# Output-store tracking in the FFN phase: one completion semaphore per output buffer parity

A Trainium2 kernel in raw Bass, reviewed for correctness before it was run.

## The reference

~~~python
import numpy as np
import jax
import jax.numpy as jnp
def _softmax(x, axis=-1):
    return jax.nn.softmax(x, axis=axis)
def _gelu(x):
    return jax.nn.gelu(x, approximate=True)
def _silu(x):
    return jax.nn.silu(x)
def _sigmoid(x):
    return jax.nn.sigmoid(x)
def _layernorm(x, axis=-1, eps=1e-05):
    m = jnp.mean(x, axis=axis, keepdims=True)
    v = jnp.var(x, axis=axis, keepdims=True)
    return (x - m) / jnp.sqrt(v + eps)
def _scatter_add(tgt, idx, src, axis=0):
    return tgt.at[idx].add(src)
def _segment_sum(src, seg, n):
    return jax.ops.segment_sum(src, seg, n)
kernel_name = 'mk_seq_postln_d1_jaxref_r8_7d66d2'
def setup_inputs(seed: int=0):
    np.random.seed(seed)
    _w = jnp.asarray
    def _L0_attn_setup():
        import jax, jax.numpy as jnp
        import numpy as np
        from jax import lax
        D_MODEL = 256
        D_STATE = 64
        D_CONV = 4
        EXPAND = 2
        HEADDIM = 64
        D_INNER = D_MODEL * EXPAND
        NHEADS = D_INNER // HEADDIM
        CONV_DIM = D_INNER + 2 * D_STATE
        D_IN_PROJ = 2 * D_INNER + 2 * D_STATE + NHEADS
        NUM_EXPERTS = 8
        TOP_K = 2
        D_FF = 4 * D_MODEL
        BATCH = 2
        SEQ = 64
        EPS = 1e-06
        def rmsnorm(x, w):
            return x * lax.rsqrt(jnp.mean(x * x, axis=-1, keepdims=True) + EPS) * w
        def silu(x):
            return x * jax.nn.sigmoid(x)
        def mamba2(x, in_proj_w, conv_w, conv_b, dt_bias, A_log, Dp, ssm_norm_w, out_proj_w):
            Bsz, L, _ = x.shape
            zxbcdt = x @ in_proj_w.T
            z, xBC, dt = jnp.split(zxbcdt, [D_INNER, D_INNER + CONV_DIM], axis=-1)
            xBC = lax.conv_general_dilated(xBC.transpose(0, 2, 1), conv_w[:, None, :], (1,), [(D_CONV - 1, 0)], feature_group_count=CONV_DIM)
            xBC = silu((xBC + conv_b[None, :, None]).transpose(0, 2, 1))
            xs, Bm, Cm = jnp.split(xBC, [D_INNER, D_INNER + D_STATE], axis=-1)
            dt = jax.nn.softplus(dt + dt_bias)
            A = -jnp.exp(A_log)
            xh = xs.reshape(Bsz, L, NHEADS, HEADDIM)
            def step(h, inp):
                dt_t, x_t, B_t, C_t = inp
                dA = jnp.exp(dt_t * A)
                h = h * dA[:, :, None, None] + dt_t[:, :, None, None] * x_t[..., None] * B_t[:, None, None, :]
                y = jnp.einsum('bhpn,bn->bhp', h, C_t)
                return (h, y)
            h0 = jnp.zeros((Bsz, NHEADS, HEADDIM, D_STATE), x.dtype)
            _, ys = lax.scan(step, h0, (dt.transpose(1, 0, 2), xh.transpose(1, 0, 2, 3), Bm.transpose(1, 0, 2), Cm.transpose(1, 0, 2)))
            y = ys.transpose(1, 0, 2, 3) + Dp[None, None, :, None] * xh
            y = y.reshape(Bsz, L, D_INNER)
            y = rmsnorm(y * silu(z), ssm_norm_w)
            return y @ out_proj_w.T
        def moe(x, gate_w, w1, w2):
            T = x.shape[0] * x.shape[1]
            xf = x.reshape(T, D_MODEL)
            logits = xf @ gate_w.T
            vals, idx = lax.top_k(logits, TOP_K)
            wts = jax.nn.softmax(vals, axis=-1)
            combine = jnp.sum(jax.nn.one_hot(idx, NUM_EXPERTS, dtype=x.dtype) * wts[..., None], axis=1)
            h = silu(jnp.einsum('td,efd->tef', xf, w1))
            eo = jnp.einsum('tef,edf->ted', h, w2)
            out = jnp.einsum('ted,te->td', eo, combine)
            probs = jax.nn.softmax(logits, axis=-1)
            lb = NUM_EXPERTS * jnp.sum(jnp.mean(probs, axis=0) ** 2)
            return (out.reshape(x.shape), lb)
        def safety(x, sp1_w, sp1_b, sp2_w, sp2_b, harm_w, harm_b, unc_w, unc_b, tox_w, tox_b):
            f = silu(x @ sp1_w.T + sp1_b) @ sp2_w.T + sp2_b
            harm = f @ harm_w.T + harm_b
            unc = jax.nn.sigmoid(f @ unc_w.T + unc_b)[..., 0]
            tox = jax.nn.sigmoid(f @ tox_w.T + tox_b)[..., 0]
            hs = jax.nn.sigmoid(harm)
            return (hs.max(-1), jnp.argmax(hs, -1), unc, tox, harm)
        def _reference_tuple_inner(x, in_proj_w, conv_w, conv_b, dt_bias, A_log, D, ssm_norm_w, out_proj_w, norm_mamba_w, norm_moe_w, gate_w, w1, w2, sp1_w, sp1_b, sp2_w, sp2_b, harm_w, harm_b, unc_w, unc_b, tox_w, tox_b):
            residual = x
            h = rmsnorm(x, norm_mamba_w)
            h = mamba2(h, in_proj_w, conv_w, conv_b, dt_bias, A_log, D, ssm_norm_w, out_proj_w) + residual
            x_moe, lb_loss = moe(rmsnorm(h, norm_moe_w), gate_w, w1, w2)
            h = h + x_moe
            risk_vals, risk_idx, unc, tox, harm = safety(h, sp1_w, sp1_b, sp2_w, sp2_b, harm_w, harm_b, unc_w, unc_b, tox_w, tox_b)
            return (h, risk_vals, risk_idx, unc, tox, harm, lb_loss)
        ks = jax.random.split(jax.random.key(seed), 24)
        s = 0.02
        n = lambda k, shape, sc=s: jax.random.normal(k, shape, jnp.float32) * sc
        return {'x': jax.random.normal(ks[0], (BATCH, SEQ, D_MODEL), jnp.float32), 'in_proj_w': n(ks[1], (D_IN_PROJ, D_MODEL)), 'conv_w': n(ks[2], (CONV_DIM, D_CONV), 0.1), 'conv_b': n(ks[3], (CONV_DIM,), 0.01), 'dt_bias': n(ks[4], (NHEADS,), 0.1), 'A_log': jnp.log(jax.random.uniform(ks[5], (NHEADS,), jnp.float32, 1.0, 16.0)), 'D': jnp.ones((NHEADS,), jnp.float32), 'ssm_norm_w': jnp.ones((D_INNER,), jnp.float32), 'out_proj_w': n(ks[6], (D_MODEL, D_INNER)), 'norm_mamba_w': jnp.ones((D_MODEL,), jnp.float32), 'norm_moe_w': jnp.ones((D_MODEL,), jnp.float32), 'gate_w': n(ks[7], (NUM_EXPERTS, D_MODEL)), 'w1': n(ks[8], (NUM_EXPERTS, D_FF, D_MODEL)), 'w2': n(ks[9], (NUM_EXPERTS, D_MODEL, D_FF)), 'sp1_w': n(ks[10], (D_MODEL // 2, D_MODEL)), 'sp1_b': jnp.zeros((D_MODEL // 2,), jnp.float32), 'sp2_w': n(ks[11], (128, D_MODEL // 2)), 'sp2_b': jnp.zeros((128,), jnp.float32), 'harm_w': n(ks[12], (5, 128)), 'harm_b': jnp.zeros((5,), jnp.float32), 'unc_w': n(ks[13], (1, 128)), 'unc_b': jnp.zeros((1,), jnp.float32), 'tox_w': n(ks[14], (1, 128)), 'tox_b': jnp.zeros((1,), jnp.float32)}
    _L0_attn_in = _L0_attn_setup()
    def _L0_ffn_setup():
        import jax, jax.numpy as jnp
        import numpy as np
        HIDDEN = 256
        INTER = 1024
        B, S = (4, 128)
        def _qmatmul(x, w_int8, scale):
            y = jnp.einsum('bsh,ho->bso', x, w_int8.astype(x.dtype))
            return y * scale
        key = jax.random.key(seed)
        ks = jax.random.split(key, 7)
        x = jax.random.normal(ks[0], (B, S, HIDDEN), dtype=jnp.float32)
        w_gate = jax.random.randint(ks[1], (HIDDEN, INTER), -128, 128, dtype=jnp.int32).astype(jnp.int8)
        w_up = jax.random.randint(ks[2], (HIDDEN, INTER), -128, 128, dtype=jnp.int32).astype(jnp.int8)
        w_down = jax.random.randint(ks[3], (INTER, HIDDEN), -128, 128, dtype=jnp.int32).astype(jnp.int8)
        s_gate = jax.random.uniform(ks[4], (INTER,), dtype=jnp.float32) * 0.02 + 0.001
        s_up = jax.random.uniform(ks[5], (INTER,), dtype=jnp.float32) * 0.02 + 0.001
        s_down = jax.random.uniform(ks[6], (HIDDEN,), dtype=jnp.float32) * 0.02 + 0.001
        return {'x': x, 'w_gate': w_gate, 'w_up': w_up, 'w_down': w_down, 's_gate': s_gate, 's_up': s_up, 's_down': s_down}
    _L0_ffn_in = _L0_ffn_setup()
    _d = {'L0_attn_x': _L0_attn_in['x'], 'L0_attn_in_proj_w': _L0_attn_in['in_proj_w'], 'L0_attn_conv_w': _L0_attn_in['conv_w'], 'L0_attn_conv_b': _L0_attn_in['conv_b'], 'L0_attn_dt_bias': _L0_attn_in['dt_bias'], 'L0_attn_A_log': _L0_attn_in['A_log'], 'L0_attn_D': _L0_attn_in['D'], 'L0_attn_ssm_norm_w': _L0_attn_in['ssm_norm_w'], 'L0_attn_out_proj_w': _L0_attn_in['out_proj_w'], 'L0_attn_norm_mamba_w': _L0_attn_in['norm_mamba_w'], 'L0_attn_norm_moe_w': _L0_attn_in['norm_moe_w'], 'L0_attn_gate_w': _L0_attn_in['gate_w'], 'L0_attn_w1': _L0_attn_in['w1'], 'L0_attn_w2': _L0_attn_in['w2'], 'L0_attn_sp1_w': _L0_attn_in['sp1_w'], 'L0_attn_sp1_b': _L0_attn_in['sp1_b'], 'L0_attn_sp2_w': _L0_attn_in['sp2_w'], 'L0_attn_sp2_b': _L0_attn_in['sp2_b'], 'L0_attn_harm_w': _L0_attn_in['harm_w'], 'L0_attn_harm_b': _L0_attn_in['harm_b'], 'L0_attn_unc_w': _L0_attn_in['unc_w'], 'L0_attn_unc_b': _L0_attn_in['unc_b'], 'L0_attn_tox_w': _L0_attn_in['tox_w'], 'L0_attn_tox_b': _L0_attn_in['tox_b'], 'L0_ffn_w_gate': _L0_ffn_in['w_gate'], 'L0_ffn_w_up': _L0_ffn_in['w_up'], 'L0_ffn_w_down': _L0_ffn_in['w_down'], 'L0_ffn_s_gate': _L0_ffn_in['s_gate'], 'L0_ffn_s_up': _L0_ffn_in['s_up'], 'L0_ffn_s_down': _L0_ffn_in['s_down']}
    _x0 = _d['L0_attn_x']
    _d['L0_attn_x'] = jax.random.normal(jax.random.fold_in(jax.random.key(seed), 1), (4, 1024, 256), dtype=_x0.dtype)
    del _x0
    return _d
def reference(L0_attn_x, L0_attn_in_proj_w, L0_attn_conv_w, L0_attn_conv_b, L0_attn_dt_bias, L0_attn_A_log, L0_attn_D, L0_attn_ssm_norm_w, L0_attn_out_proj_w, L0_attn_norm_mamba_w, L0_attn_norm_moe_w, L0_attn_gate_w, L0_attn_w1, L0_attn_w2, L0_attn_sp1_w, L0_attn_sp1_b, L0_attn_sp2_w, L0_attn_sp2_b, L0_attn_harm_w, L0_attn_harm_b, L0_attn_unc_w, L0_attn_unc_b, L0_attn_tox_w, L0_attn_tox_b, L0_ffn_w_gate, L0_ffn_w_up, L0_ffn_w_down, L0_ffn_s_gate, L0_ffn_s_up, L0_ffn_s_down):
    def _L0_attn_ref(x, in_proj_w, conv_w, conv_b, dt_bias, A_log, D, ssm_norm_w, out_proj_w, norm_mamba_w, norm_moe_w, gate_w, w1, w2, sp1_w, sp1_b, sp2_w, sp2_b, harm_w, harm_b, unc_w, unc_b, tox_w, tox_b):
        import jax, jax.numpy as jnp
        import numpy as np
        from jax import lax
        D_MODEL = 256
        D_STATE = 64
        D_CONV = 4
        EXPAND = 2
        HEADDIM = 64
        D_INNER = D_MODEL * EXPAND
        NHEADS = D_INNER // HEADDIM
        CONV_DIM = D_INNER + 2 * D_STATE
        D_IN_PROJ = 2 * D_INNER + 2 * D_STATE + NHEADS
        NUM_EXPERTS = 8
        TOP_K = 2
        D_FF = 4 * D_MODEL
        BATCH = 2
        SEQ = 64
        EPS = 1e-06
        def rmsnorm(x, w):
            return x * lax.rsqrt(jnp.mean(x * x, axis=-1, keepdims=True) + EPS) * w
        def silu(x):
            return x * jax.nn.sigmoid(x)
        def mamba2(x, in_proj_w, conv_w, conv_b, dt_bias, A_log, Dp, ssm_norm_w, out_proj_w):
            Bsz, L, _ = x.shape
            zxbcdt = x @ in_proj_w.T
            z, xBC, dt = jnp.split(zxbcdt, [D_INNER, D_INNER + CONV_DIM], axis=-1)
            xBC = lax.conv_general_dilated(xBC.transpose(0, 2, 1), conv_w[:, None, :], (1,), [(D_CONV - 1, 0)], feature_group_count=CONV_DIM)
            xBC = silu((xBC + conv_b[None, :, None]).transpose(0, 2, 1))
            xs, Bm, Cm = jnp.split(xBC, [D_INNER, D_INNER + D_STATE], axis=-1)
            dt = jax.nn.softplus(dt + dt_bias)
            A = -jnp.exp(A_log)
            xh = xs.reshape(Bsz, L, NHEADS, HEADDIM)
            def step(h, inp):
                dt_t, x_t, B_t, C_t = inp
                dA = jnp.exp(dt_t * A)
                h = h * dA[:, :, None, None] + dt_t[:, :, None, None] * x_t[..., None] * B_t[:, None, None, :]
                y = jnp.einsum('bhpn,bn->bhp', h, C_t)
                return (h, y)
            h0 = jnp.zeros((Bsz, NHEADS, HEADDIM, D_STATE), x.dtype)
            _, ys = lax.scan(step, h0, (dt.transpose(1, 0, 2), xh.transpose(1, 0, 2, 3), Bm.transpose(1, 0, 2), Cm.transpose(1, 0, 2)))
            y = ys.transpose(1, 0, 2, 3) + Dp[None, None, :, None] * xh
            y = y.reshape(Bsz, L, D_INNER)
            y = rmsnorm(y * silu(z), ssm_norm_w)
            return y @ out_proj_w.T
        def moe(x, gate_w, w1, w2):
            T = x.shape[0] * x.shape[1]
            xf = x.reshape(T, D_MODEL)
            logits = xf @ gate_w.T
            vals, idx = lax.top_k(logits, TOP_K)
            wts = jax.nn.softmax(vals, axis=-1)
            combine = jnp.sum(jax.nn.one_hot(idx, NUM_EXPERTS, dtype=x.dtype) * wts[..., None], axis=1)
            h = silu(jnp.einsum('td,efd->tef', xf, w1))
            eo = jnp.einsum('tef,edf->ted', h, w2)
            out = jnp.einsum('ted,te->td', eo, combine)
            probs = jax.nn.softmax(logits, axis=-1)
            lb = NUM_EXPERTS * jnp.sum(jnp.mean(probs, axis=0) ** 2)
            return (out.reshape(x.shape), lb)
        def safety(x, sp1_w, sp1_b, sp2_w, sp2_b, harm_w, harm_b, unc_w, unc_b, tox_w, tox_b):
            f = silu(x @ sp1_w.T + sp1_b) @ sp2_w.T + sp2_b
            harm = f @ harm_w.T + harm_b
            unc = jax.nn.sigmoid(f @ unc_w.T + unc_b)[..., 0]
            tox = jax.nn.sigmoid(f @ tox_w.T + tox_b)[..., 0]
            hs = jax.nn.sigmoid(harm)
            return (hs.max(-1), jnp.argmax(hs, -1), unc, tox, harm)
        def _reference_tuple_inner(x, in_proj_w, conv_w, conv_b, dt_bias, A_log, D, ssm_norm_w, out_proj_w, norm_mamba_w, norm_moe_w, gate_w, w1, w2, sp1_w, sp1_b, sp2_w, sp2_b, harm_w, harm_b, unc_w, unc_b, tox_w, tox_b):
            residual = x
            h = rmsnorm(x, norm_mamba_w)
            h = mamba2(h, in_proj_w, conv_w, conv_b, dt_bias, A_log, D, ssm_norm_w, out_proj_w) + residual
            x_moe, lb_loss = moe(rmsnorm(h, norm_moe_w), gate_w, w1, w2)
            h = h + x_moe
            risk_vals, risk_idx, unc, tox, harm = safety(h, sp1_w, sp1_b, sp2_w, sp2_b, harm_w, harm_b, unc_w, unc_b, tox_w, tox_b)
            return (h, risk_vals, risk_idx, unc, tox, harm, lb_loss)
        return _reference_tuple_inner(x, in_proj_w, conv_w, conv_b, dt_bias, A_log, D, ssm_norm_w, out_proj_w, norm_mamba_w, norm_moe_w, gate_w, w1, w2, sp1_w, sp1_b, sp2_w, sp2_b, harm_w, harm_b, unc_w, unc_b, tox_w, tox_b)[0]
    def _L0_ffn_ref(x, w_gate, w_up, w_down, s_gate, s_up, s_down):
        import jax, jax.numpy as jnp
        import numpy as np
        HIDDEN = 256
        INTER = 1024
        B, S = (4, 128)
        def _qmatmul(x, w_int8, scale):
            y = jnp.einsum('bsh,ho->bso', x, w_int8.astype(x.dtype))
            return y * scale
        gate = jax.nn.silu(_qmatmul(x, w_gate, s_gate))
        up = _qmatmul(x, w_up, s_up)
        fuse = gate * up
        return _qmatmul(fuse, w_down, s_down)
    x = L0_attn_x
    x = _layernorm(x + _L0_attn_ref(x, L0_attn_in_proj_w, L0_attn_conv_w, L0_attn_conv_b, L0_attn_dt_bias, L0_attn_A_log, L0_attn_D, L0_attn_ssm_norm_w, L0_attn_out_proj_w, L0_attn_norm_mamba_w, L0_attn_norm_moe_w, L0_attn_gate_w, L0_attn_w1, L0_attn_w2, L0_attn_sp1_w, L0_attn_sp1_b, L0_attn_sp2_w, L0_attn_sp2_b, L0_attn_harm_w, L0_attn_harm_b, L0_attn_unc_w, L0_attn_unc_b, L0_attn_tox_w, L0_attn_tox_b), axis=-1)
    x = _layernorm(x + _L0_ffn_ref(x, L0_ffn_w_gate, L0_ffn_w_up, L0_ffn_w_down, L0_ffn_s_gate, L0_ffn_s_up, L0_ffn_s_down), axis=-1)
    return x
_drawn_inputs = setup_inputs
def setup_inputs(seed=0):
    import zlib
    import numpy as np
    out = dict(_drawn_inputs(seed))
    spreads = {'L0_attn_D': (1.0, 0.2),
     'L0_attn_ssm_norm_w': (1.0, 0.2),
     'L0_attn_norm_mamba_w': (1.0, 0.2),
     'L0_attn_norm_moe_w': (1.0, 0.6),
     'L0_attn_sp1_b': (0.0, 0.1),
     'L0_attn_sp2_b': (0.0, 0.1),
     'L0_attn_harm_b': (0.0, 0.1)}
    factors = {'L0_attn_dt_bias': 200.0, 'L0_attn_A_log': 64.0}
    for name, (base, spread) in spreads.items():
        noise = np.random.default_rng([zlib.crc32(name.encode()), seed]).standard_normal(out[name].shape)
        drawn = base * np.exp(spread * noise) if base else spread * noise
        out[name] = jnp.asarray(drawn.astype(out[name].dtype))
    for name, factor in factors.items():
        out[name] = (out[name] * factor).astype(out[name].dtype)
    return out
~~~

## The kernel before

This version failed with a semaphore race:

~~~text
SemaphoreRace: Activation (I-5910) waits for semaphore $229 f_out_stored >= 16, which can be met by SP (I-5394) (incremented it to 16) and also by SP (I-5396) (incremented it to 32): on hardware the wait may pass after either.
~~~

Parts that the change does not touch are left out, as marked.

~~~python
from contextlib import ExitStack
import concourse.bass as bass
from concourse import mybir
F32 = mybir.dt.float32
F32R = mybir.dt.float32r
I32 = mybir.dt.int32
U32 = mybir.dt.uint32
I8 = mybir.dt.int8
ALU = mybir.AluOpType
ACT = mybir.ActivationFunctionType
AX = mybir.AxisListType
P = 128
D = 256
KD = D // P
B, L = 4, 1024
T = B * L
DI = 512
KI = DI // P
NS = 64
NH = 8
HD = DI // NH
CONV = DI + 2 * NS
KC = CONV // P
TAPS = 4
PROJ = 2 * DI + 2 * NS + NH
COL_X, COL_BC, COL_DT = DI, 2 * DI, 2 * DI + 2 * NS
GT = 512
CH = GT // P
NG = T // GT
NE = 8
FF = 1024
KF = FF // P
ROWS = 256
RT = ROWS // P
REGION = T + ROWS
RMS_EPS = 1e-6
LN_EPS = 1e-5
A_LOG_MAX = 80.0
DECAY_MIN = -1e30
SMALL = 1.0 / 64
SOFT_LINKS = 11
ROUTE_LINKS = 14
SMALL_DMAS = 8 + 2 * CH
TILES = KC + KI
ITEMS, FIRST, PAD_ROW, TABLE = 0, NE + 1, 2 * NE + 2, 3 * NE + 2
# ... lines 46 to 55 left out
FFN_W = 2 * KD * FF + KF * D
MAX_ITEMS = 2 * T // ROWS + NE
LA_T = 4
# ... lines 59 to 76 left out
def mamba_phase(nc, io, dram, cst, routing):
    with ExitStack() as ctx:
        def sb(name, shape, dt=F32):
            return ctx.enter_context(nc.sbuf_tensor(name, shape, dt))
        def sem(name):
            return ctx.enter_context(nc.semaphore(name))
# ... lines 83 to 145 left out
        bank = [ctx.enter_context(nc.psum_tensor(f"bank{i}", [P, 512], F32)) for i in range(8)]
# ... lines 147 to 153 left out
        s = {n: sem(n) for n in (
# ... lines 155 to 160 left out
            "inter_done", "intra_done", "state_done", "state_ready", "yin_ready", "ytok_ready",
            "yt_done", "yd_ready", "yg_ready", "ysq_ready", "out_done", "ms2_ready", "rs2_ready",
            "h1_ready", "xres_ready", "ss3_ready", "ms3_ready", "rs3_ready", "xm_ready", "xmt_done",
            "xmt_ready", "logit_done", "logit_ready", "route_link", "hot_ready", "rank_done",
# ... lines 165 to 204 left out
        def _(pool):
# ... lines 206 to 222 left out
            def tail_norm(q):
                pool.wait_ge(s["ms2_ready"], q + 1)
                nc.gpsimd.tensor_tensor(tail_stat[:, 1:2], tail_stat[:, 0:1], half[:, 0:1], ALU.pow)\
                    .then_inc(s["rs2_ready"], 1)
            def tail_norm3(q):
                pool.wait_ge(s["ms3_ready"], q + 1)
# ... lines 229 to 595 left out
        def _(dve):
# ... lines 597 to 694 left out
            def tail_b(g, j, c, q):
                dve.wait_ge(s["rs2_ready"], q + 1)
                wait(dve, s["ss3_ready"], q)
                stt(h1[:], out_ps, tail_stat[:, 1:2], x_in[:, j, c, :], ALU.mult, ALU.add)\
# ... lines 699 to 854 left out
def expert_phase(nc, io, dram, cst, routing):
    with ExitStack() as ctx:
        def sb(name, shape, dt=F32):
            return ctx.enter_context(nc.sbuf_tensor("e_" + name, shape, dt))
        def sem(name):
            return ctx.enter_context(nc.semaphore("e_" + name))
# ... lines 861 to 877 left out
        bank = [ctx.enter_context(nc.psum_tensor(f"e_bank{i}", [P, 512], F32)) for i in range(7)]
# ... lines 879 to 917 left out
                pool.wait_ge(s["w_in"], 16 * (e + 1))
                passed()
                for n in range(2):
                    t = slice(n * half_w, (n + 1) * half_w)
                    nc.gpsimd.tensor_copy(w_hi[:, par, t], stage[:, t]).then_inc(s["w_split"], 1)
                    pool.wait_ge(s["w_split"], 2 * e + n + 1)
                    nc.gpsimd.tensor_tensor(w_lo[:, par, t], stage[:, t], w_hi[:, par, t].bitcast(F32),
                                            ALU.subtract).then_inc(s["w_ready"], 1)
            def load(e, source):
                pool.wait_ge(s["w_ready"], 2 * e)
                pool.dma_start(stage[:], io["w12"][source]).then_inc(s["w_in"], 16)
            pool.dma_start(stage[:], io["w12"][0]).then_inc(s["w_in"], 16)
            load(1, 1)
            split(1, 1)
            load(2, 2)
            passed.times = NE // 2 - 1
            with pool.Fori(1, NE // 2) as pair:
                for par in range(2):
                    e = 2 * pair + par
                    freed = pool.value_load(table[0:1, bass.ds(FIRST - 1 + e, 1)], min_val=0, max_val=MAX_ITEMS)
                    pool.wait_ge(s["y_done"], freed + 1)
                    split(e, par)
                    if par == 0:
                        load(e + 1, e + 1)
                    else:
                        load(e + 1, pool.snap((e + 1) % NE))
            pool.wait_ge(s["w_in"], 16 * (NE + 1))
            passed.done()
        @block.scalar
        def _(act):
            act.sem_inc(s["y_out"], 1)
            act.sem_inc(s["y_stored"], 16)
            nc.scalar.activation(share[:, 1], gap_all[:], ACT.Exp).then_inc(s["share_exp"], 1)
            def x_parts(i):
                act.wait_ge(s["xt_done"], i + 2)
                for k in range(KD):
                    nc.scalar.activation(x_hi[:, k], xt_ps[:, k * ROWS:(k + 1) * ROWS], ACT.Copy,
                                         scale=moe_w[:, k:k + 1]).then_inc(s["x_hi_ready"], 1)
            act.wait_ge(s["w_in"], 16)
            for n in range(2):
                t = slice(n * half_w, (n + 1) * half_w)
                nc.scalar.activation(w_hi[:, 0, t], stage[:, t], ACT.Copy).then_inc(s["w_split"], 1)
            x_parts(0)
            act.wait_ge(s["zeros_ready"], 1)
            for n in range(T * 2 // ROWS, MAX_ITEMS):
                act.dma_start(dram["back"][n * ROWS:(n + 1) * ROWS, :].rearrange("(r p) d -> p r d", p=P), zeros[:])\
                    .then_inc(s["back_filled"], 16)
            def body(e, par, items, first):
                with act.Fori(0, items) as g:
                    i = first + g
                    for p in range(pairs):
                        act.wait_ge(s["h_done"], pairs * i + p + 1)
                        if p == 0:
                            act.wait_ge(s["y_done"], i + 1)
                        nc.scalar.activation(flat(h_hi[:, 2 * p:2 * p + 2]), h_ps[p][:], ACT.Silu)\
                            .then_inc(s["h_hi_ready"], 1)
                        nc.scalar.activation(h_ps[p][:], h_ps[p][:], ACT.Silu)\
                            .then_inc(s["h_act_ready"], 1)
                    x_parts(i + 1)
                    act.wait_ge(s["y_stored"], 16 * (i + 1))
                    act.wait_ge(s["y_done"], i + 2)
                    for r in range(RT):
                        nc.scalar.activation(y_rows[:, r, :], y_ps[r][:, 0:D], ACT.Copy).then_inc(s["y_out"], 1)
                    act.wait_ge(s["y_out"], RT * (i + 1) + 1)
                    act.wait_ge(s["back_filled"], 16 * (MAX_ITEMS - T * 2 // ROWS))
                    at = nc.s_assert_within(i, 0, MAX_ITEMS - 1, skip_runtime_bounds_check_because=
                                            "two rows a token and each expert's last item padded: 39 items at most")
                    act.dma_start(dram["back"][bass.ds(at * ROWS, ROWS), :]
                                  .rearrange("(r p) d -> p r d", p=P), y_rows[:]).then_inc(s["y_stored"], 16)
            experts(act, body)
            total = act.value_load(table[0:1, FIRST + NE:FIRST + NE + 1], min_val=0, max_val=MAX_ITEMS)
            act.wait_ge(s["y_stored"], 16 * (total + 1))
            nc.scalar.activation(y_rows[:, 0, 0:1], y_rows[:, 0, 1:2], ACT.Copy)
        @block.tensor
        def _(pe):
            passed = Pass(pe, s["pe_passed"])
            passed.times = NE // 2
            pe.sem_inc(s["xt_done"], 1)
            pe.sem_inc(s["y_done"], 1)
            mm = nc.tensor.matmul
            def transposes(i):
                pe.wait_ge(s["x_in"], 16 * (i + 1))
                for k in range(KD):
                    for r in range(RT):
                        t = nc.tensor.transpose(xt_ps[:, k * ROWS + r * P:k * ROWS + (r + 1) * P],
                                                x_rows[:, r, k * P:(k + 1) * P], ident[:])
                t.then_inc(s["xt_done"], 1)
            transposes(0)
            def body(e, par, items, first):
                pe.wait_ge(s["w_ready"], 2 * (e + 1))
                passed()
                w1h = w_hi[:, par, 0:W1].rearrange("p (k f) -> p k f", k=KD)
                w1l = w_lo[:, par, 0:W1].rearrange("p (k f) -> p k f", k=KD)
                w2h = w_hi[:, par, W1:].rearrange("p (k d) -> p k d", k=KF)
                w2l = w_lo[:, par, W1:].rearrange("p (k d) -> p k d", k=KF)
                with pe.Fori(0, items) as g:
                    i = first + g
                    pe.wait_ge(s["x_lo_ready"], KD * (i + 1))
                    for p in range(pairs):
                        pe.wait_ge(s["h_lo_ready"], pairs * i + 1)
                        for n in range(2):
                            f = 2 * p + n
                            out = h_ps[p][:, n * ROWS:(n + 1) * ROWS]
                            for k in range(KD):
                                t = slice(f * P, (f + 1) * P)
                                mm(out, w1h[:, k, t], x_hi[:, k], start=k == 0, stop=False)
                                mm(out, w1h[:, k, t], x_lo[:, k], start=False, stop=False)
                                r = mm(out, w1l[:, k, t], x_hi[:, k], start=False, stop=k == KD - 1)
                        r.then_inc(s["h_done"], 1)
                    transposes(i + 1)
                    pe.wait_ge(s["y_out"], RT * i + 1)
                    order = [(r, p) for r in range(RT) for p in range(pairs - 1)] + [(r, pairs - 1) for r in range(RT)]
                    for r, p in order:
                        pe.wait_ge(s["h_lo_ready"], pairs * i + p + 2)
                        for k in (2 * p, 2 * p + 1):
                            t = slice(r * P, (r + 1) * P)
                            out = y_ps[r][:, 0:D]
                            mm(out, h_hi[:, k, t], w2h[:, k], start=k == 0, stop=False)
                            mm(out, h_hi[:, k, t], w2l[:, k], start=False, stop=False)
                            m = mm(out, h_lo[:, k, t], w2h[:, k], start=False, stop=k == KF - 1)
                    m.then_inc(s["y_done"], 1)
            experts(pe, body)
            passed.done()
        @block.vector
        def _(dve):
            tt, stt, ts = nc.vector.tensor_tensor, nc.vector.scalar_tensor_tensor, nc.vector.tensor_scalar
            dve.sem_inc(s["h_lo_ready"], 1)
            dve.wait_ge(s["share_exp"], 1)
            link = Link(dve, s["share_link"], 0)
            link(ts(share[:, 0], share[:, 1], 1.0, None, ALU.add))
            link(nc.vector.reciprocal(share[:, 0], share[:, 0]))
            link(tt(share[:, 1], share[:, 1], share[:, 0], ALU.mult))
            rows = routing["rows"]
            for e in range(1, NE):
                link(ts(moved[:], rows[:], float(e * REGION), routing["step"][:, e - 1:e], ALU.is_ge, ALU.mult))
                link(tt(shift[:], shift[:], moved[:], ALU.add) if e > 1 else nc.vector.tensor_copy(shift[:], moved[:]))
            tt(routing["back_rows"][:], rows[:], shift[:], ALU.add).then_inc(s["ffn_ready"], 1)
            for n in range(2):
                t = slice(n * half_w, (n + 1) * half_w)
                dve.wait_ge(s["w_split"], n + 1)
                tt(w_lo[:, 0, t], stage[:, t], w_hi[:, 0, t].bitcast(F32), ALU.subtract).then_inc(s["w_ready"], 1)
            def x_parts(i):
                dve.wait_ge(s["x_hi_ready"], KD * (i + 1))
                for k in range(KD):
                    stt(x_lo[:, k], xt_ps[:, k * ROWS:(k + 1) * ROWS], moe_w[:, k:k + 1], x_hi[:, k].bitcast(F32),
                        ALU.mult, ALU.subtract).then_inc(s["x_lo_ready"], 1)
            x_parts(0)
            dve.wait_ge(s["w8_in"], 16)
            nc.vector.tensor_copy(cst["ffn_w"][:], w8[:]).then_inc(s["ffn_ready"], 1)
            def body(e, par, items, first):
                with dve.Fori(0, items) as g:
                    i = first + g
                    dve.wait_ge(s["y_done"], i + 1)
                    for p in range(pairs):
                        n = pairs * i + p
                        dve.wait_ge(s["h_hi_ready"], n + 1)
                        dve.wait_ge(s["h_act_ready"], n + 1)
                        tt(flat(h_lo[:, 2 * p:2 * p + 2]), h_ps[p][:],
                           flat(h_hi[:, 2 * p:2 * p + 2]).bitcast(F32), ALU.subtract).then_inc(s["h_lo_ready"], 1)
                    x_parts(i + 1)
            experts(dve, body)
def zeros_dram_view(dram):
    return dram["sent"][0:ROWS, :].rearrange("(r p) d -> p r d", p=P)
def ffn_phase(nc, io, dram, cst, routing, out):
    with ExitStack() as ctx:
        def sb(name, shape, dt=F32):
            return ctx.enter_context(nc.sbuf_tensor("f_" + name, shape, dt))
        def sem(name):
            return ctx.enter_context(nc.semaphore("f_" + name))
        ident, half, w = cst["ident"], cst["half"], cst["ffn_w"]
        wg = w[:, 0:KD * FF].rearrange("p (k f) -> p k f", k=KD)
        wu = w[:, KD * FF:2 * KD * FF].rearrange("p (k f) -> p k f", k=KD)
        wd = w[:, 2 * KD * FF:].rearrange("p (k d) -> p k d", k=KF)
        s_gu = sb("s_gu", [P, 2, KF])
        s_down = sb("s_down", [P, D])
        back = sb("back", [P, 2, CH, 2, D])
        res = sb("res", [P, 2, CH, D])
        mixed = sb("mixed", [P, CH, D])
        bn = sb("bn", [P, 2, CH, 6])
        mv = sb("mv", [P, CH, 2])
        norm = sb("norm", [P, 3, CH])
        x1 = sb("x1", [P, X1_BUFS, CH, D])
        x_hi = sb("x_hi", [P, 2, KD, GT], F32R)
        x_lo = sb("x_lo", [P, 2, KD, GT], F32R)
        gate = sb("gate", [P, 2, GT])
        fused = sb("fused", [P, FUSED, GT])
        f_hi = sb("f_hi", [P, 2, KF, GT], F32R)
        f_lo = sb("f_lo", [P, 2, KF, GT], F32R)
        y = sb("y", [P, 2, CH, D])
        mv2 = sb("mv2", [P, CH, 2])
        norm2 = sb("norm2", [P, 3, CH])
        out_t = sb("out_t", [P, 2, CH, D])
        rows, share = routing["back_rows"], routing["share"]
        bank = [ctx.enter_context(nc.psum_tensor(f"f_bank{i}", [P, 512], F32)) for i in range(8)]
        gate_ps, up_ps, xt_ps, down_ps = bank[0:2], bank[2:4], bank[4:6], bank[6:8]
        s = {n: sem(n) for n in (
            "scales_in", "back_in0", "back_in1", "res_in0", "res_in1", "mixed_one", "mixed_both",
            "mix_stats", "mix_moments", "var_ready", "rs_ready", "shift_ready", "x1_ready",
            "xt_done", "x_hi_ready", "x_lo_ready", "gate_done", "up_done", "gate_ready", "fused_ready",
            "f_hi_ready", "f_lo_ready", "down_done", "y_scaled", "y_ready", "y_stats", "y_moments",
            "var2_ready", "rs2_ready", "shift2_ready", "out_ready", "out_stored")}
        block = ctx.enter_context(nc.Block())
        @block.sync
        def _(sp):
            def fetch(g):
                if g >= 2:
                    sp.wait_ge(s["mixed_one"], g - 1)
                sp.dma_start(res[:, g % 2], dram["x_res"][g]).then_inc(s[f"res_in{g % 2}"], 16)
            def store(g):
                sp.wait_ge(s["out_ready"], g + 1)
                sp.dma_start(out[g], out_t[:, g % 2]).then_inc(s["out_stored"], 16)
            fetch(0)
            fetch(1)
            sp.dma_start(s_gu[:], io["s_gu"]).then_inc(s["scales_in"], 16)
            sp.dma_start(s_down[:], io["s_down"].partition_broadcast(P)).then_inc(s["scales_in"], 16)
            for g in range(2, NG):
                fetch(g)
            for g in range(NG):
                store(g)
            sp.wait_ge(s["out_stored"], 16 * NG)
        @block.gpsimd
        def _(pool):
            def gather(g):
                if g >= 2:
                    pool.wait_ge(s["mixed_both"], g - 1)
                for n in range(2 * CH):
                    at = 2 * CH * g + n
                    nc.gpsimd.indirect_dma_start(
                        out=back[:, g % 2, n // 2, n % 2, :], out_offset=None, in_=dram["back"],
                        in_offset=bass.IndirectOffsetOnAxis(ap=rows[:, at:at + 1], axis=0))\
                        .then_inc(s[f"back_in{g % 2}"], 16)
            def deviation(g, tile, ready, done):
                pool.wait_ge(s[ready], g + 1)
                nc.gpsimd.tensor_tensor(tile[:, 1], tile[:, 0], half[:], ALU.pow).then_inc(s[done], 1)
            gather(0)
            gather(1)
            deviation(0, norm, "var_ready", "rs_ready")
            for g in range(NG + 2):
                if g + 1 < NG:
                    deviation(g + 1, norm, "var_ready", "rs_ready")
                if g >= 2:
                    deviation(g - 2, norm2, "var2_ready", "rs2_ready")
                if g + 2 < NG:
                    gather(g + 2)
        @block.scalar
        def _(act):
            act.wait_ge(s["scales_in"], 32)
            def normalize(to, x, tile, done):
                for c in range(CH):
                    i = nc.scalar.activation(to[:, c], x[:, c], ACT.Identity, bias=tile[:, 2, c:c + 1],
                                             scale=tile[:, 1, c:c + 1])
                i.then_inc(s[done], 1)
            def scale1(g):
                act.wait_ge(s["shift_ready"], g + 1)
                if g >= X1_BUFS:
                    act.wait_ge(s["y_ready"], g - X1_BUFS + 1)
                normalize(x1[:, g % X1_BUFS], mixed, norm, "x1_ready")
            def scale2(g):
                act.wait_ge(s["shift2_ready"], g + 1)
                if g >= 2:
                    act.wait_ge(s["out_stored"], 16 * (g - 1))
                normalize(out_t[:, g % 2], y[:, g % 2], norm2, "out_ready")
            def x_parts(g):
                for k in range(KD):
                    act.wait_ge(s["xt_done"], KD * g + k + 1)
                    nc.scalar.activation(x_hi[:, g % 2, k], xt_ps[k][:], ACT.Copy).then_inc(s["x_hi_ready"], 1)
            def part(n):
                act.wait_ge(s["fused_ready"], n + 1)
                nc.scalar.activation(f_hi[:, n // KF % 2, n % KF], fused[:, n % FUSED], ACT.Copy)\
                    .then_inc(s["f_hi_ready"], 1)
            scale1(0)
            x_parts(0)
            for n in range(NG * KF):
                g, f = divmod(n, KF)
                act.wait_ge(s["gate_done"], n + 1)
                if n >= 2:
                    act.wait_ge(s["fused_ready"], n - 1)
                nc.scalar.activation(gate[:, f % 2], gate_ps[f % 2][:], ACT.Silu, scale=s_gu[:, 0, f:f + 1])\
                    .then_inc(s["gate_ready"], 1)
                if n:
                    part(n - 1)
                if f == 3 and g + 1 < NG:
                    scale1(g + 1)
                if f == 6 and g + 1 < NG:
                    x_parts(g + 1)
                if f == 7 and g >= 2:
                    scale2(g - 2)
            part(NG * KF - 1)
            scale2(NG - 2)
            scale2(NG - 1)
        @block.tensor
        def _(pe):
            mm = nc.tensor.matmul
            def transposes(g):
                pe.wait_ge(s["x1_ready"], g + 1)
                if g:
                    pe.wait_ge(s["x_lo_ready"], KD * g)
                for k in range(KD):
                    for c in range(CH):
                        i = nc.tensor.transpose(xt_ps[k][:, c * P:(c + 1) * P],
                                                x1[:, g % X1_BUFS, c, k * P:(k + 1) * P], ident[:])
                    i.then_inc(s["xt_done"], 1)
            def unit(g, f):
                n = KF * g + f
                t = slice(f * P, (f + 1) * P)
                if f == 0:
                    pe.wait_ge(s["x_lo_ready"], KD * (g + 1))
                for w_t, ps, done, freed in ((wg, gate_ps, "gate_done", "gate_ready"),
                                             (wu, up_ps, "up_done", "fused_ready")):
                    if n >= 2:
                        pe.wait_ge(s[freed], n - 1)
                    for k in range(KD):
                        mm(ps[f % 2][:], w_t[:, k, t], x_hi[:, g % 2, k], start=k == 0, stop=False)
                        i = mm(ps[f % 2][:], w_t[:, k, t], x_lo[:, g % 2, k], start=False, stop=k == KD - 1)
                    i.then_inc(s[done], 1)
            def down(g, f):
                c = f // 2
                o = down_ps[c // 2][:, (c % 2) * D:(c % 2 + 1) * D]
                if g and f % 4 == 0:
                    pe.wait_ge(s["y_scaled"], 2 * (g - 1) + f // 4 + 1)
                for k in range(KF // 2 * (f % 2), KF // 2 * (f % 2 + 1)):
                    if c == 0:
                        pe.wait_ge(s["f_lo_ready"], KF * g + k + 1)
                    t = slice(c * P, (c + 1) * P)
                    mm(o, f_hi[:, g % 2, k, t], wd[:, k], start=k == 0, stop=False)
                    i = mm(o, f_lo[:, g % 2, k, t], wd[:, k], start=False, stop=k == KF - 1)
                if f % 2:
                    i.then_inc(s["down_done"], 1)
            transposes(0)
            for g in range(NG):
                for f in range(KF):
                    unit(g, f)
                    if g:
                        down(g - 1, f)
                    if f == 4 and g + 1 < NG:
                        transposes(g + 1)
            for f in range(KF):
                down(NG - 1, f)
        @block.vector
        def _(dve):
            tt, stt, ts = nc.vector.tensor_tensor, nc.vector.scalar_tensor_tensor, nc.vector.tensor_scalar
            dve.wait_ge(s["scales_in"], 32)
            def mix_first(g):
                dve.wait_ge(s[f"back_in{g % 2}"], 16 * 2 * CH * (g // 2 + 1))
                dve.wait_ge(s[f"res_in{g % 2}"], 16 * (g // 2 + 1))
                if g:
                    dve.wait_ge(s["x1_ready"], g)
                for c in range(CH):
                    i = stt(mixed[:, c], back[:, g % 2, c, 0], share[:, 0, CH * g + c:CH * g + c + 1],
                            res[:, g % 2, c], ALU.mult, ALU.add)
                i.then_inc(s["mixed_one"], 1)
            def mix_second(g):
                dve.wait_ge(s["mixed_one"], g + 1)
                for c in range(CH):
                    i = stt(mixed[:, c], back[:, g % 2, c, 1], share[:, 1, CH * g + c:CH * g + c + 1],
                            mixed[:, c], ALU.mult, ALU.add)
                i.then_inc(s["mixed_both"], 1)
            def stats(g, n, x, ready, done):
                dve.wait_ge(s[ready], g + 1)
                for c in range(CH):
                    i = nc.vector.bn_stats(bn[:, n, c], x[:, c])
                i.then_inc(s[done], 1)
            def moments(g, n, to, tile, stated, aggregated, done):
                dve.wait_ge(s[stated], g + 1)
                for c in range(CH):
                    i = nc.vector.bn_aggr(to[:, c], bn[:, n, c])
                i.then_inc(s[aggregated], 1)
                dve.wait_ge(s[aggregated], g + 1)
                ts(tile[:, 0], to[:, :, 1], LN_EPS, None, ALU.add).then_inc(s[done], 1)
            def shift(g, to, tile, ready, done):
                dve.wait_ge(s[ready], g + 1)
                stt(tile[:, 2], to[:, :, 0], -1.0, tile[:, 1], ALU.mult, ALU.mult).then_inc(s[done], 1)
            def mix_moments(g):
                moments(g, 0, mv, norm, "mix_stats", "mix_moments", "var_ready")
            def mix_shift(g):
                shift(g, mv, norm, "rs_ready", "shift_ready")
            def y_moments(g):
                moments(g, 1, mv2, norm2, "y_stats", "y_moments", "var2_ready")
            def y_shift(g):
                shift(g, mv2, norm2, "rs2_ready", "shift2_ready")
            def scale_down(g, n):
                dve.wait_ge(s["down_done"], CH * g + 2 * n + 2)
                if g >= 2:
                    dve.wait_ge(s["out_ready"], g - 1)
                tt(y[:, g % 2, 2 * n:2 * n + 2], down_ps[n][:].rearrange("p (c d) -> p c d", c=2),
                   bcast(s_down[:], 1, 2), ALU.mult).then_inc(s["y_scaled"], 1)
            def add_x1(g):
                dve.wait_ge(s["y_scaled"], 2 * g + 2)
                tt(y[:, g % 2], y[:, g % 2], x1[:, g % X1_BUFS], ALU.add).then_inc(s["y_ready"], 1)
            def x_parts(g):
                for k in range(KD):
                    dve.wait_ge(s["x_hi_ready"], KD * g + k + 1)
                    tt(x_lo[:, g % 2, k], xt_ps[k][:], x_hi[:, g % 2, k].bitcast(F32), ALU.subtract)\
                        .then_inc(s["x_lo_ready"], 1)
            def fuse(n):
                f = n % KF
                dve.wait_ge(s["up_done"], n + 1)
                dve.wait_ge(s["gate_ready"], n + 1)
                if n >= FUSED:
                    dve.wait_ge(s["f_lo_ready"], n - FUSED + 1)
                stt(fused[:, n % FUSED], up_ps[f % 2][:], s_gu[:, 1, f:f + 1], gate[:, f % 2], ALU.mult, ALU.mult)\
                    .then_inc(s["fused_ready"], 1)
            def part(n):
                g, f = divmod(n, KF)
                dve.wait_ge(s["f_hi_ready"], n + 1)
                tt(f_lo[:, g % 2, f], fused[:, n % FUSED], f_hi[:, g % 2, f].bitcast(F32), ALU.subtract)\
                    .then_inc(s["f_lo_ready"], 1)
            def between(g, f):
                if f == 0:
                    if g >= 2:
                        scale_down(g - 2, 1)
                    if g + 1 < NG:
                        mix_moments(g + 1)
                if f == 1 and g >= 2:
                    add_x1(g - 2)
                if f == 2:
                    if g + 1 < NG:
                        mix_shift(g + 1)
                    if g >= 2:
                        stats(g - 2, 1, y[:, g % 2], "y_ready", "y_stats")
                if f == 3 and g >= 2:
                    y_moments(g - 2)
                if f == 4:
                    if 1 <= g <= NG:
                        scale_down(g - 1, 0)
                    if g + 2 < NG:
                        mix_first(g + 2)
                if f == 5:
                    if g >= 2:
                        y_shift(g - 2)
                    if g + 2 < NG:
                        mix_second(g + 2)
                if f == 6 and g + 1 < NG:
                    x_parts(g + 1)
                if f == 7 and g + 2 < NG:
                    stats(g + 2, 0, mixed, "mixed_both", "mix_stats")
            mix_first(0)
            mix_second(0)
            stats(0, 0, mixed, "mixed_both", "mix_stats")
            mix_moments(0)
            mix_shift(0)
            mix_first(1)
            mix_second(1)
            stats(1, 0, mixed, "mixed_both", "mix_stats")
            x_parts(0)
            for n in range(NG * KF):
                fuse(n)
                if n:
                    part(n - 1)
                between(*divmod(n, KF))
            part(NG * KF - 1)
            for g in (NG, NG + 1):
                for f in range(KF):
                    between(g, f)
def build(nc, io, out):
    dram = {
        "sent": nc.dram_tensor("sent_rows", [NE * REGION, D], F32, kind="Internal").ap(),
        "back": nc.dram_tensor("back_rows", [MAX_ITEMS * ROWS, D], F32, kind="Internal").ap(),
        "x_res": nc.dram_tensor("x_res_dram", [NG, P, CH, D], F32, kind="Internal").ap(),
    }
    with ExitStack() as ctx:
        def sb(name, shape, dt=F32):
            return ctx.enter_context(nc.sbuf_tensor(name, shape, dt))
# ... lines 1381 to 1392 left out
        cst["started"] = ctx.enter_context(nc.semaphore("constants_ready"))
        with nc.semaphore("filled") as filled, nc.Block() as block:
# ... lines 1395 to 1413 left out
def kernel(**inputs):
# ... lines 1415 to 1444 left out
    io = {n[3:]: nc.dram_tensor(n, a.shape, mybir.dt.from_np(a.dtype), kind="ExternalInput").ap()
          for n, a in arrays.items()}
    out = nc.dram_tensor("out", [NG, P, CH, D], F32, kind="ExternalOutput").ap()
# ... lines 1448 to 1452 left out
~~~

## The change

The FFN phase double-buffers its output tile `out_t`, and the scalar engine must not refill a half until the store from it has landed. Two stores can be in flight, so the single counter `out_stored` is split into `out_stored0` and `out_stored1`, indexed by `g % 2` like `res_in0/1` and `back_in0/1`. Each wait then has only one outstanding DMA that can meet it. The closing waits on SP are split the same way.

~~~diff
--- before.py
+++ after.py
@@ -1114,9 +1114,9 @@
             "scales_in", "back_in0", "back_in1", "res_in0", "res_in1", "mixed_one", "mixed_both",
             "mix_stats", "mix_moments", "var_ready", "rs_ready", "shift_ready", "x1_ready",
             "xt_done", "x_hi_ready", "x_lo_ready", "gate_done", "up_done", "gate_ready", "fused_ready",
             "f_hi_ready", "f_lo_ready", "down_done", "y_scaled", "y_ready", "y_stats", "y_moments",
-            "var2_ready", "rs2_ready", "shift2_ready", "out_ready", "out_stored")}
+            "var2_ready", "rs2_ready", "shift2_ready", "out_ready", "out_stored0", "out_stored1")}
         block = ctx.enter_context(nc.Block())
         @block.sync
         def _(sp):
             def fetch(g):
@@ -1124,18 +1124,19 @@
                     sp.wait_ge(s["mixed_one"], g - 1)
                 sp.dma_start(res[:, g % 2], dram["x_res"][g]).then_inc(s[f"res_in{g % 2}"], 16)
             def store(g):
                 sp.wait_ge(s["out_ready"], g + 1)
-                sp.dma_start(out[g], out_t[:, g % 2]).then_inc(s["out_stored"], 16)
+                sp.dma_start(out[g], out_t[:, g % 2]).then_inc(s[f"out_stored{g % 2}"], 16)
             fetch(0)
             fetch(1)
             sp.dma_start(s_gu[:], io["s_gu"]).then_inc(s["scales_in"], 16)
             sp.dma_start(s_down[:], io["s_down"].partition_broadcast(P)).then_inc(s["scales_in"], 16)
             for g in range(2, NG):
                 fetch(g)
             for g in range(NG):
                 store(g)
-            sp.wait_ge(s["out_stored"], 16 * NG)
+            sp.wait_ge(s["out_stored0"], 16 * (NG // 2))
+            sp.wait_ge(s["out_stored1"], 16 * (NG // 2))
         @block.gpsimd
         def _(pool):
             def gather(g):
                 if g >= 2:
@@ -1174,9 +1175,9 @@
                 normalize(x1[:, g % X1_BUFS], mixed, norm, "x1_ready")
             def scale2(g):
                 act.wait_ge(s["shift2_ready"], g + 1)
                 if g >= 2:
-                    act.wait_ge(s["out_stored"], 16 * (g - 1))
+                    act.wait_ge(s[f"out_stored{g % 2}"], 16 * (g // 2))
                 normalize(out_t[:, g % 2], y[:, g % 2], norm2, "out_ready")
             def x_parts(g):
                 for k in range(KD):
                     act.wait_ge(s["xt_done"], KD * g + k + 1)
~~~

## The check

The check is the build for the chip, then a run in the instruction-level simulator with its race detector on. The run must end, and the outputs must be finite and agree with the reference within bounds. The ways it can end:

A. it passes
B. a data race: two accesses to the same memory (SBUF, PSUM or DRAM) that nothing orders, a PSUM bank conflict among them
C. a semaphore race: a wait that different increments can meet, or an increment or clear that is not ordered with a wait and can change what the wait sees
D. deadlock or hang: instructions wait on each other for ever, whether the build finds the cycle, the simulator stops, or the run times out
E. NaN or inf turns up in an output or on the way
F. wrong values: finite, but they differ from the reference by more than the check allows
G. a read of memory that was never written or still holds another tile's data, or an access out of bounds
H. the build refuses the kernel: no space, an operand or instruction that the hardware rules do not allow, or a check of the builder such as low-precision accumulation
I. the chip stops the program with an error

## The review, before the run

**The changed semaphores.** NG is 4096/512 = 8.
- `scale2(g)` waits for `out_stored{g%2} >= 16*(g//2)`. For g=2 that is 16 (store 0), for g=6 it is 48 (stores 0, 2, 4), and for g=7 it is 48 (stores 1, 3, 5).
- `store(g)` waits for `out_ready >= g + 1`, which `scale2(g)` sets after its own wait. The next increment on that parity is therefore ordered behind the wait, and the reported ambiguity is gone.
- Each parity gets four stores, so the final waits for `16 * (NG // 2)` = 64 are exact.
- No reference to the old key remains in `ffn_phase`. One more semaphore after $229 should fit within 256.

**Deadlock.** SP issues every fetch before `store(0)`. The last, `fetch(7)`, needs `mixed_one >= 6`, from `mix_first(5)` at DVE slot (3,4). ACT first needs store 0 in `scale2(2)` at (4,7). There is no cycle.

**Other DMA semaphores.** `scales_in` is waited on at its full total of 32. `back_in` is waited on at 128 per group, and the next gather on that parity follows `mixed_both`. `res_in` has one fetch outstanding per parity. All are safe.

**PSUM.** `gate_ps` and `up_ps` are released by `gate_ready` and `fused_ready` at n-1. `xt_ps` is released by `x_lo_ready`. `down_ps` is released by `y_scaled`, and each bank's two column groups run one after the other. All are safe.

**SBUF buffers.**
- `mixed` and `norm`: `mix_first(g)` waits for `x1_ready >= g`, so everything it leads to follows `scale1(g-1)`. Safe.
- `x1`: guarded by `y_ready`. Safe.
- `fused`: guarded by `f_lo_ready`. Safe.
- `f_hi`, `f_lo`, `x_hi`, `x_lo`: ordered by in-order PE completion seen through `gate_done` or `up_done`. Safe.
- `y`: `scale_down(g)` waits for `out_ready >= g - 1`, so `scale2(g-2)` has finished with that half. Safe.

**`norm2` is the doubtful one.** It has a single buffer. `scale2(g)` on ACT reads `tile[:, 1, c:c+1]` and `tile[:, 2, c:c+1]`. For the next group, Pool overwrites `tile[:, 1]` in `deviation(g+1, norm2, ...)`, and DVE overwrites `tile[:, 2]` in `y_shift(g+1)`. No explicit wait says that `scale2(g)` has finished.

In the steady loop the order is indirect. `y_moments(g+1)` runs at DVE slot (g+3,3). The `fuse` there waits for a `gate_ready` that ACT issues after `scale2(g)` at (g+2,7). The pair g=5 and 6 is covered by the last `part(NG * KF - 1)`, whose `f_hi_ready >= 64` comes from ACT after `scale2(5)`.

The last pair, g=6 and 7, has no such link:
- ACT ends with `part(63)`, `scale2(6)`, `scale2(7)`. `scale2(6)` starts after `y_shift(6)` at DVE slot (8,5) and after store 4.
- DVE continues with `scale_down(7, 1)`, waiting for `down_done >= 32` and `out_ready >= 6`. The value 6 means `scale2(5)`; `scale2(6)` would be 7.
- `add_x1(7)`, `stats(7)` and `y_moments(7)` wait only on DVE's own semaphores. `var2_ready` then reaches 8.
- Pool's `deviation(7, norm2, "var2_ready", "rs2_ready")` waits only for that 8 and writes `norm2[:, 1]`.
- PE's `down(7, *)` waits on `y_scaled` and `f_lo_ready`, so it adds no path from `scale2(6)`.

Pool's write to `norm2[:, 1]` and ACT's read in `scale2(6)` are therefore unordered. So are DVE's `y_shift(7)` write to `norm2[:, 2]` and the same ACT instructions. The usual timing probably lets ACT finish first, so values could be right, but a detector working on ordering should object. The earlier report stopped at a wait on value 16, which is `scale2(2)` at ACT slot (4,7), so this tail may not have been judged yet.

**Numerics.** Activations are split into high and low float32r parts, and int8 weights need no second part. The variance has epsilon added before `pow`. Nothing here looks likely to break the bounds.

The place deserving least trust is `norm2` across `scale2(6)` and `deviation(7)`.

A 0.21, B 0.66, C 0.05, D 0.01, E 0.01, F 0.03, G 0.01, H 0.02, I 0.00

Forecast: B

## The result

The version failed with a data race.

~~~text
RaceCondition: Single-core race (core 0)
WRITE(f_norm2) without proper synchronization with prior op READ(f_norm2) which is Activation instruction #1073, but this WRITE is only synchronized with Activation instructions through #1072.
Prior Instruction I-6077 : ACT Activation wait:S[f_out_stored0]>=48 out=[dt.float32@f_out_t_set:[[2048, 128], [1, 256]]] in=[dt.float32@f_y_set:[[2048, 128], [1, 256]], dt.float32@f_norm2_set+8:[[12, 128], [1, 1]], dt.float32@f_norm2_set+4:[[12, 128], [1, 1]], 0] func=ActivationFunctionType.Identity 
Current Instruction I-5642 :  PL TensorTensor wait:S[f_var2_ready]>=8 out=[dt.float32@f_norm2_set+4:[[12, 128], [1, 4]]] in=[dt.float32@f_norm2_set:[[12, 128], [1, 4]], dt.float32@half_set:[[4, 128], [1, 4]]] op=AluOpType.pow  update:S[f_rs2_ready]++1
Prior Instruction Traceback:
  File 
~~~

## The repair

A later version passed the same check. Against the failing version:

~~~diff
--- before.py
+++ after.py
@@ -1141,29 +1141,31 @@
             def gather(g):
                 if g >= 2:
                     pool.wait_ge(s["mixed_both"], g - 1)
                 for n in range(2 * CH):
                     at = 2 * CH * g + n
                     nc.gpsimd.indirect_dma_start(
                         out=back[:, g % 2, n // 2, n % 2, :], out_offset=None, in_=dram["back"],
                         in_offset=bass.IndirectOffsetOnAxis(ap=rows[:, at:at + 1], axis=0))\
                         .then_inc(s[f"back_in{g % 2}"], 16)
-            def deviation(g, tile, ready, done):
+            def deviation(g, tile, ready, read, done):
                 pool.wait_ge(s[ready], g + 1)
+                if g:
+                    pool.wait_ge(s[read], g)
                 nc.gpsimd.tensor_tensor(tile[:, 1], tile[:, 0], half[:], ALU.pow).then_inc(s[done], 1)
             gather(0)
             gather(1)
-            deviation(0, norm, "var_ready", "rs_ready")
+            deviation(0, norm, "var_ready", "x1_ready", "rs_ready")
             for g in range(NG + 2):
                 if g + 1 < NG:
-                    deviation(g + 1, norm, "var_ready", "rs_ready")
+                    deviation(g + 1, norm, "var_ready", "x1_ready", "rs_ready")
                 if g >= 2:
-                    deviation(g - 2, norm2, "var2_ready", "rs2_ready")
+                    deviation(g - 2, norm2, "var2_ready", "out_ready", "rs2_ready")
                 if g + 2 < NG:
                     gather(g + 2)
         @block.scalar
         def _(act):
             act.wait_ge(s["scales_in"], 32)
             def normalize(to, x, tile, done):
                 for c in range(CH):
                     i = nc.scalar.activation(to[:, c], x[:, c], ACT.Identity, bias=tile[:, 2, c:c + 1],
                                              scale=tile[:, 1, c:c + 1])
~~~

## Why

**The pair.** The tool's two instructions can be placed from their waits.
- The prior read carries `wait:S[f_out_stored0]>=48`. `scale2(g)` waits for `16 * (g // 2)` on parity `g % 2`, so 48 on parity 0 means g = 6. Its operands `f_norm2_set+8` and `f_norm2_set+4` are `tile[:, 2, c:c + 1]` and `tile[:, 1, c:c + 1]` for c = 0.
- The write carries `S[f_var2_ready]>=8`. `deviation` waits for `g + 1`, so this is g = 7, writing `tile[:, 1]` at offset 4.

`norm2 = sb("norm2", [P, 3, CH])` has one copy. Group 7's Pool result therefore goes into the words that ACT reads for group 6.

**Why nothing orders them.** Pool's only wait is `pool.wait_ge(s[ready], g + 1)` on `var2_ready`, which DVE raises in `y_moments`. The write is safe only if DVE has waited, directly or through another engine, for something ACT did after reading.

For earlier groups it has. `y_moments(g + 1)` runs at DVE slot (g+3, 3), after a `fuse` whose `gate_ready` ACT raises later than `scale2(g)` at (g+2, 7). That covers g up to 4. For g = 5, `part(63)` on DVE needs `f_hi_ready` 64, which ACT raises after `scale2(5)`.

After the loop ACT runs `part(NG * KF - 1)`, `scale2(NG - 2)`, `scale2(NG - 1)`. DVE's waits after its own `part(63)` reach no later ACT work:
- `scale_down(7, ...)` asks for `out_ready >= 6`, which is `scale2(5)`.
- `add_x1(7)`, `stats` and `y_moments(7)` wait on semaphores that DVE raises itself.
- `down_done` comes from PE, whose `down` waits on DVE.

So Pool knows of ACT's work up to `part(63)` and no further. This fits the message that the write is synchronized "through #1072" while the read is #1073. The exact numbering of ACT instructions is not shown.

**Relation to the change.** The split into `out_stored0` and `out_stored1` did its work: the earlier semaphore race is not the report here. It did not create this race. The `deviation`, `norm2` and `y_moments` lines are the same in the earlier version, whose run stopped at a wait for 16, that is, at `scale2(2)`.

**The repair.** `deviation` gains `if g: pool.wait_ge(s[read], g)`, with `"out_ready"` passed for `norm2`. For g = 7 Pool now waits for `out_ready >= 7`, raised by the last of the four activations in `scale2(6)`, so all its reads are finished.

The same wait covers DVE's write of `tile[:, 2]`. `y_shift(7)` waits for `rs2_ready` 8, which Pool raises only afterwards. This is a real ordering and not a silenced check. It closes no cycle: `scale2(6)` needs group 6's shift and an earlier store, neither of which depends on `deviation(7)`.

The `"x1_ready"` argument for `norm` has nothing to do with the report. `mix_first(g)` already waits for `x1_ready >= g` before the chain that raises `var_ready`. Leaving that half out was not run.

**Not settled.** The runs do not show whether any value would have come out wrong, nor whether `y_shift(7)`'s write would also have been reported had the run gone on past the Pool write.

## On a chip

It could do harm: if Pool's `pow` for group 7 landed before ACT finished reading those words in `scale2(6)`, rows of group 6 would be scaled with group 7's deviation, and nothing in the kernel would report it. This rests on the code and on the Trainium skill, "Trainium Architecture — The Big Picture", which says the engines run independently and unsynchronised access to the same memory is a real hazard. DVE has work to do between `y_shift(6)` and `var2_ready` 8, so ACT may usually finish first, but nothing shown measures that.

## The review in hindsight

The review was right in the letter, the buffer and the two instructions. The deciding step was following the single-copy `norm2` into the epilogue instead of stopping at the steady loop, where `gate_ready` orders the reuse by accident. It separated the pairs: those in the steady loop covered by the `fuse` wait, 5 and 6 by `part(NG * KF - 1)`, 6 and 7 by nothing.

The second good step was reading `out_ready >= 6` as `scale2(5)` and noting that "`scale2(6)` would be 7". Seven is the value the repair waits for at g = 7. It also saw that the earlier run had stopped at `scale2(2)`, so that report said nothing about the tail. No real flaw shows in this chain.

## What to carry to other kernels

When a single-copy buffer is handed between engines without a wait of its own, find the chain that orders its reuse and check that the chain still exists in the last trips. Here the main loop's waits ordered it, and after the loop the consumer had reads left that no wait ahead of the next write covered. A checker that stops at its first report says nothing about later instructions, so after repairing one race, trace the rest of the phase again, epilogue included.
